# A change to a kernel

A Trainium2 kernel in raw Bass. Each change is traced through the code before it is run; then its result is given, and at the end why.

## The kernel

This version passes the check below.

~~~python
import concourse.bass as bass
from concourse import mybir
from contextlib import ExitStack
import itertools
def dlrm_tower(nc, dense, ids, tables, w1, b1, w2, b2, w3, out):
    fp32, f32r = mybir.dt.float32, mybir.dt.float32r
    fp16, i32, u8 = mybir.dt.float16, mybir.dt.int32, mybir.dt.uint8
    ALU = mybir.AluOpType
    ACT = mybir.ActivationFunctionType
    P = 128
    B, D = dense.shape
    NF = len(tables)
    F = NF + 1
    FP = 32
    TILES = B // P
    SUPER = TILES // 2
    SB = 2 * P
    N1, N2 = w1.shape[1], w2.shape[1]
    PAIRS = F * (F - 1) // 2
    ZC = 3
    ZB = 3
    ZN = [F - 1 - i for i in range(0, F - 1, ZB)]
    ZAT = [ZB * sum(ZN[:b]) for b in range(len(ZN))]
    ZK = ZB * sum(ZN) // ZC
    assert ZK * ZC == ZB * sum(ZN) and ZK <= P
    QUADS = P // 4
    LOOKUPS = [[5, 16], [1, 2], [7, 8], [10, 11]]
    ONEHOT = [f for group in LOOKUPS for f in group]
    GROUPS = [[0, 3, 6, 9], [12, 13, 14, 15], [20, 22, 24, NF], [17, 18, 19], [21, 23, 25], [4]]
    GATHERED = [f for group in GROUPS for f in group if f != NF]
    SLOTS = GATHERED + [NF]
    ROW_BATCH, ROW_BYTES = 16, 4 * D
    BY_ROW, BY_ROW_TILES = 21, [(2, 0), (3, 0), (4, 1), (5, 1), (7, 0)]
    BATCHES = 3
    def by_row(s, t, f):
        return f == BY_ROW and (s, t) in BY_ROW_TILES
    DENSE_GROUP = [NF in group for group in GROUPS].index(True)
    ROW_GROUP = [BY_ROW in group for group in GROUPS].index(True)
    PARTS = [[0, 1, 2], [3], [4], [5]]
    def gathers_of(s, t, part):
        return [f for g in PARTS[part] for f in GROUPS[g] if f != NF and not by_row(s, t, f)]
    def gathers_until(s, t, part):
        return sum(len(gathers_of(u, t, part)) for u in range(s + 1))
    DENSE_SLOT = SLOTS.index(NF)
    NG, NO = len(GATHERED), len(ONEHOT)
    NT = NO + 1
    ROWS = tables[ONEHOT[0]].shape[0]
    CH = 8
    RP = ROWS // CH
    RS = RP // 16 * 16
    NL = len(LOOKUPS)
    AT = [sum(len(x) for x in LOOKUPS[:g]) for g in range(NL)]
    HOTS = 2
    HALF = NO // 2
    assert AT[NL // 2] == HALF
    RING = 3
    assert (SUPER - 2) % RING == 0
    def slot(phase, t):
        return (2 * phase + t) % RING
    def first_tile(phase):
        return 0 if slot(phase, 0) < slot(phase, 1) else 1
    W1Z_RUNS = []
    row = 0
    for i in range(F - 1):
        at, left = ZAT[i // ZB] + i % ZB * ZN[i // ZB], F - 1 - i
        while left:
            n = min(left, ZK - at % ZK)
            W1Z_RUNS.append((at // ZK, at % ZK, row, n))
            at, row, left = at + n, row + n, left - n
    PIECES = []
    for c in range(ZC):
        stop = next(b + 1 for b in range(len(ZN)) if ZAT[b] + ZB * ZN[b] >= (c + 1) * ZK)
        PIECES.append(range(PIECES[-1].stop if PIECES else 0, stop))
    GP = 8
    QG = QUADS // GP
    GW, GC = 3 * FP + F, F - 1
    assert QG * 4 * GC <= 512
    assert sorted(ONEHOT + SLOTS) == list(range(F)) and all(tables[f].shape[0] == ROWS for f in ONEHOT)
    ROWT = [[("rows", t, g) for g in range(len(GROUPS))] for t in range(2)]
    PER, FILLS = 2 * len(GROUPS), 3
    assert PER % FILLS == 0
    def fill_of(s, name):
        n = name[1] if name[0] == "ids" else NL + len(GROUPS) * name[1] + name[2]
        return n % FILLS, s * (PER // FILLS) + n // FILLS + 1
    ctx = ExitStack()
    with ctx:
        def sb(name, shape, dt):
            return ctx.enter_context(nc.sbuf_tensor(name, shape, dt))
        def pb(name, shape, dt):
            return ctx.enter_context(nc.psum_tensor(name, shape, dt))
        def sem(name):
            return ctx.enter_context(nc.semaphore(name))
        gather_ids = sb("gather_ids", [P, TILES, NF], i32)
        ids_rows = sb("ids_rows", [P, SB], fp16)
        row_ids = sb("row_ids", [SUPER * NT, 2, P], i32)
        rows_by_row = sb("rows_by_row", [P, 2, D], fp32)
        minus_row = sb("minus_row", [P, 1], fp32)
        first_copy = sb("first_copy", [P, 1], fp32)
        ident = sb("ident", [P, P], fp32)
        ident16 = sb("ident16", [P, P], fp16)
        table_hi = sb("table_hi", [RP, NO, CH, D], f32r)
        table_lo = sb("table_lo", [RP, NO, CH, D], f32r)
        ids_all = sb("ids_all", [P, NL, 2, SB], fp16)
        onehot = sb("onehot", [RP, HOTS, CH, SB], f32r)
        rows = sb("rows", [P, 2, NG + 1, D], fp32)
        features = sb("features", [P, RING, P, FP], fp32)
        slots_flat = [features[:, i].rearrange("p c f -> p (c f)") for i in range(RING)]
        ids_half = slots_flat[0][:, 0:SB // 2].bitcast(fp16).rearrange("p (t k) -> p t k", t=2)[:, :, 0:SUPER * NT]
        scratch = sb("scratch", [P, RING * SB + 2 * ZC * ZK], fp32)
        denseT = scratch[:, 0:RING * SB].rearrange("p (r n) -> p r n", r=RING)
        z = scratch[:, RING * SB:].rearrange("p (t n) -> p t n", t=2)
        gram_sb = sb("gram_sb", [P, 2, F, QUADS], fp32)
        grams, gramsT = gram_sb[:, 0], gram_sb[:, 1]
        zT_hi = sb("zT_hi", [ZK, ZC, SB], f32r)
        zT_lo = sb("zT_lo", [ZK, ZC, SB], f32r)
        h1 = sb("h1", [P, N1 // P, SB], fp32)
        h2 = sb("h2", [P, 2, N2], fp32)
        w1z_raw = [h1[0:ZK, 0:2, :].rearrange("p a b -> p (a b)"), h1[0:ZK, 2:4, :].rearrange("p a b -> p (a b)"),
                   h2[0:ZK, :, :].rearrange("p a b -> p (a b)")]
        y = sb("y", [P, TILES], fp32)
        def place(flat, n):
            return flat[0:RP, n * CH * D:(n + 1) * CH * D].rearrange("p (k d) -> p k d", k=CH)
        rows1 = rows[:, 1].rearrange("p g d -> p (g d)")
        ROWS_PLACES, SLOT_PLACES = 2, P * FP // (CH * D)
        table_raw = ([place(rows1, n) for n in range(ROWS_PLACES)]
                     + [place(slots_flat[2], n) for n in range(SLOT_PLACES)]
                     + [place(scratch[:, RING * SB + 2 * ZC * ZK - CH * D:], 0),
                        place(gram_sb[:, :, :, :].rearrange("p a f q -> p (a f q)"), 0)])
        assert len(table_raw) == NO and DENSE_SLOT * D >= ROWS_PLACES * CH * D
        w1z_hi = sb("w1z_hi", [ZK, ZC, N1], f32r)
        w1z_lo = sb("w1z_lo", [ZK, ZC, N1], f32r)
        w1d = sb("w1d", [P, N1], fp32)
        w2_sb = sb("w2_sb", [P, N1 // P, N2], fp32)
        w3_rows = sb("w3_rows", [P, N2], fp32)
        b1_sb = sb("b1_sb", [P, N1 // P], fp32)
        b2_rows = sb("b2_rows", [P, N2], fp32)
        ids_dram = nc.dram_tensor("ids_dram", (SUPER * NT, SB), fp16, kind="Internal").ap()
        lookp = [pb(f"lookp{i}", [P, 512], fp32) for i in range(2)]
        gramp = [pb(f"gramp{i}", [P, 512], fp32) for i in range(2)]
        fillp = [pb(f"fillp{i}", [P, 512], fp32) for i in range(2)] + [gramp[0]]
        mlpp = pb("mlpp", [P, 2, 512], fp32)
        idsp = mlpp[0:SUPER * NT, 0, 0:P].bitcast(fp16)
        zp = [mlpp[0:ZK, 1, 0:ZC * P], gramp[1][0:ZK, 0:ZC * P]]
        def z_bank(s, t):
            return zp[1] if s == SUPER - 1 else zp[t]
        spare = slots_flat[[x for x in range(RING) if x not in (slot((SUPER - 1) % RING, 0), slot((SUPER - 1) % RING, 1))][0]]
        w1z = spare[0:ZK, 0:ZC * N1].rearrange("p (c n) -> p c n", c=ZC)
        zT = spare[0:ZK, ZC * N1:ZC * (N1 + SB)].rearrange("p (t c n) -> p t c n", t=2, c=ZC)
        tile_h1p = [lookp, [mlpp[:, 0, :], mlpp[:, 1, :]]]
        tile_h2p = [fillp[0][:, 0:N2], fillp[1][:, 0:N2]]
        last_gramp = [gramp[1], fillp[0], fillp[1], gramp[0]]
        last_zp = [gramp[1][0:ZK, 0:P], gramp[0][0:ZK, 0:P], gramp[1][0:ZK, P:2 * P]]
        gather_ids_loaded = sem("gather_ids_loaded")
        table_loaded = [sem(f"table_loaded{k}") for k in range(NO)]
        w1z_loaded = sem("w1z_loaded")
        w1z_zeroed = sem("w1z_zeroed")
        weights_loaded = sem("weights_loaded")
        rows_gathered = [[sem(f"rows_gathered{i}_{part}") for part in range(len(PARTS))] for i in range(2)]
        dense_loaded = [sem(f"dense_loaded{i}") for i in range(2)]
        gather_begun = sem("gather_begun")
        out_stored = sem("out_stored")
        zeroed = sem("zeroed")
        ids_rows_zeroed = sem("ids_rows_zeroed")
        ident_made = sem("ident_made")
        ident16_made = sem("ident16_made")
        ids_cast = sem("ids_cast")
        ids_transposed = sem("ids_transposed")
        ids_ready = sem("ids_ready")
        hi_ready = sem("hi_ready")
        lo_ready = sem("lo_ready")
        w1z_hi_ready = sem("w1z_hi_ready")
        w1z_lo_ready = sem("w1z_lo_ready")
        z_filled = sem("z_filled")
        zT_hi_ready = sem("zT_hi_ready")
        zT_lo_ready = sem("zT_lo_ready")
        pads_zeroed = [sem(f"pads_zeroed{i}") for i in range(RING)]
        onehot_half = sem("onehot_half")
        onehot_built = sem("onehot_built")
        looked_up = sem("looked_up")
        lookup_drained = sem("lookup_drained")
        rows_numbered = sem("rows_numbered")
        bank_filled = [sem(f"bank_filled{i}") for i in range(FILLS)]
        bank_drained = [sem(f"bank_drained{i}") for i in range(FILLS)]
        gram_filled = sem("gram_filled")
        gram_drained = sem("gram_drained")
        gram_turned = sem("gram_turned")
        z_packed = sem("z_packed")
        h1_filled = sem("h1_filled")
        h1_ready = sem("h1_ready")
        h2_filled = sem("h2_filled")
        h2_ready = sem("h2_ready")
        ids_stored = sem("ids_stored")
        row_ids_ready = sem("row_ids_ready")
        rows_by_row_loaded = [sem(f"rows_by_row_loaded{i}") for i in range(2)]
        ids_spread = [sem(f"ids_spread{i}") for i in range(2)]
        ids_shifted = sem("ids_shifted")
        y_ready = sem("y_ready")
        grams_zeroed = sem("grams_zeroed")
        gram_drained_dve = sem("gram_drained_dve")
        w1z_joined = sem("w1z_joined")
        zT_ready = sem("zT_ready")
        last_turned = sem("last_turned")
        last_packed = sem("last_packed")
        last_z_filled = sem("last_z_filled")
        last_zT_ready = sem("last_zT_ready")
        tile_h1_filled = sem("tile_h1_filled")
        tile_h1_ready = sem("tile_h1_ready")
        tile_h2_filled = sem("tile_h2_filled")
        tile_h2_ready = sem("tile_h2_ready")
        block = ctx.enter_context(nc.Block())
        def ids_half_of(half):
            return ids_all[0:RP, half * NL // 2:(half + 1) * NL // 2].rearrange("p g j c -> p (g j) c")
        def spreads_until(s):
            return sum(1 + first_tile(u % RING) for u in range(1, s + 1))
        def last_tile(s, t):
            return s * 2 + t == TILES - 1
        def gram_bank(s, t, g):
            return last_gramp[g % len(last_gramp)] if last_tile(s, t) else gramp[g % 2]
        def tile_unit(t, n):
            return tile_h1p[t][n // 2][:, n % 2 * P:(n % 2 + 1) * P]
        def wait_filled(eng, s, name):
            bank, count = fill_of(s, name)
            eng.wait_ge(bank_filled[bank], count)
            return bank
        def wait_drained(eng, s, name):
            bank, count = fill_of(s, name)
            eng.wait_ge(bank_drained[bank], count)
        def run_of(fs):
            return slice(fs[0], fs[-1] + 1, fs[1] - fs[0] if len(fs) > 1 else 1)
        dense_v = dense.rearrange("(p t) d -> p t d", t=TILES)
        @block.sync
        def _(sp):
            ids_v = ids.rearrange("(p t) f -> p t f", t=TILES)
            sp.dma_start(gather_ids[:, :, :], ids_v).then_inc(gather_ids_loaded, 16)
            def load_dense(t, tile):
                sp.dma_start(rows[:, t, DENSE_SLOT, :], dense_v[:, tile, :]).then_inc(dense_loaded[t], 16)
            for k, f in enumerate(ONEHOT):
                rows_v = tables[f].rearrange("(p k) d -> p k d", k=CH)
                if k == ROWS_PLACES:
                    sp.wait_ge(pads_zeroed[2], 1)
                elif k == NO - 1:
                    sp.wait_ge(grams_zeroed, 1)
                sp.dma_start(table_raw[k][0:RS], rows_v[0:RS]).then_inc(table_loaded[k], 16)
                sp.dma_start(table_raw[k][RS:RP], rows_v[RS:RP]).then_inc(table_loaded[k], 16)
                if k < 2:
                    load_dense(k, k)
            sp.wait_ge(ids_ready, 1)
            sp.dma_start(ids_dram, ids_rows[0:SUPER * NT, :]).then_inc(ids_stored, 16)
            sp.wait_ge(w1z_zeroed, 2)
            for c, at, row, n in W1Z_RUNS:
                sp.dma_start(w1z_raw[c][at:at + n, :], w1[row:row + n, :]).then_inc(w1z_loaded, 16)
            sp.wait_ge(ids_stored, 16)
            def spread_ids(u, half):
                sp.wait_ge(onehot_built, (u - 1) * NO + (half + 1) * HALF)
                row = ids_dram[u * NT + half * HALF:u * NT + (half + 1) * HALF, :]
                if first_tile(u % RING) == 0:
                    sp.dma_start(ids_half_of(half), bass.AP(row.tensor, row.offset, [[0, RP], [SB, HALF], [1, SB]])).then_inc(ids_spread[half], 16)
                else:
                    for t in range(2):
                        sp.dma_start(ids_half_of(half)[:, :, (1 - t) * P:(2 - t) * P],
                                     bass.AP(row.tensor, row.offset + t * P, [[0, RP], [SB, HALF], [1, P]])).then_inc(ids_spread[half], 16)
            spread_ids(1, 0)
            sp.dma_start(w1d[:, :], w1[PAIRS:PAIRS + D, :]).then_inc(weights_loaded, 16)
            sp.dma_start(w2_sb[:, :, :], w2.rearrange("(c p) n -> p c n", p=P)).then_inc(weights_loaded, 16)
            sp.dma_start(w3_rows[:, :], bass.AP(w3.tensor, w3.offset, [[0, P], [1, N2]])).then_inc(weights_loaded, 16)
            sp.dma_start(b1_sb[:, :], b1.rearrange("(c p) -> p c", p=P),
                         allow_slow_non_contiguous=True).then_inc(weights_loaded, 16)
            sp.dma_start(b2_rows[:, :], bass.AP(b2.tensor, b2.offset, [[0, P], [1, N2]])).then_inc(weights_loaded, 16)
            spread_ids(1, 1)
            def load_rows(batch):
                n, c = batch // (P // ROW_BATCH), batch % (P // ROW_BATCH) * ROW_BATCH
                s, t = BY_ROW_TILES[n]
                if n >= 2:
                    before, at = BY_ROW_TILES[n - 2]
                    wait_drained(sp, before, ROWT[at][ROW_GROUP])
                k = s * NT + NO
                _, places = nc.values_load_multi_w_load_instructions(
                    row_ids[k:k + 1, t, c:c + ROW_BATCH], engines=[mybir.EngineType.SP],
                    min_val=0, max_val=(tables[BY_ROW].shape[0] - 1) * ROW_BYTES,
                    skip_runtime_bounds_check_because="row numbers lie within their table")
                for j, place in enumerate(places):
                    sp.dma_start(rows_by_row[c + j:c + j + 1, n % 2, :].bitcast(u8),
                                 by_row_bytes[bass.ds(place, ROW_BYTES)].unsqueeze(0)).then_inc(rows_by_row_loaded[n % 2], 16)
            batches = iter(range(len(BY_ROW_TILES) * (P // ROW_BATCH)))
            by_row_bytes = tables[BY_ROW].rearrange("v d -> (v d)").bitcast(u8)
            sp.wait_ge(row_ids_ready, 1)
            for s in range(1, SUPER):
                for t in range(2):
                    wait_drained(sp, s - 1, ROWT[t][-1])
                    load_dense(t, s * 2 + t)
                    if s < SUPER - 1:
                        spread_ids(s + 1, t)
                    for batch in itertools.islice(batches, BATCHES):
                        load_rows(batch)
            assert next(batches, None) is None
            sp.wait_ge(y_ready, SUPER + 1)
            sp.dma_start(out.rearrange("(p t) o -> p (t o)", t=TILES), y[:, :]).then_inc(out_stored, 16)
            sp.wait_ge(out_stored, 16)
        WEIGHTS = 5 * 16
        @block.gpsimd
        def _(pool):
            pool.memset(ids_rows[:, :].bitcast(fp32), 0.0).then_inc(ids_rows_zeroed, 1)
            pool.wait_ge(zeroed, 1)
            pool.affine_select(out=ident[:, :], in_=ident[:, :], compare_op=ALU.not_equal, fill=1.0,
                               base=0, pattern=[[-1, P]], channel_multiplier=1).then_inc(ident_made, 1)
            pool.iota(minus_row[:, :], [[0, 1]], base=0, channel_multiplier=-CH,
                      allow_small_or_imprecise_dtypes=True).then_inc(rows_numbered, 1)
            pool.wait_ge(gather_ids_loaded, 16)
            def gather(t, s):
                pool.sem_inc(gather_begun, 1)
                for part in range(len(PARTS)):
                    for f in gathers_of(s, t, part):
                        pool.indirect_dma_start(
                            rows[:, t, SLOTS.index(f), :], None, tables[f],
                            bass.IndirectOffsetOnAxis(ap=gather_ids[:, s * 2 + t, f:f + 1], axis=0)).then_inc(rows_gathered[t][part], 16)
            gather(0, 0)
            pool.wait_ge(lo_ready, ROWS_PLACES)
            gather(1, 0)
            for s in range(1, SUPER):
                for t in range(2):
                    wait_drained(pool, s - 1, ROWT[t][-1])
                    gather(t, s)
        @block.tensor
        def _(pe):
            def open_fill(s, name):
                bank, count = fill_of(s, name)
                if not isinstance(count, int) or count > 1:
                    pe.wait_ge(bank_drained[bank], count - 1)
                return bank
            def ids_fill(it, s, g):
                bank = open_fill(it, ("ids", g))
                for j in range(len(LOOKUPS[g])):
                    row = ident16[:, bass.ds(s * NT + AT[g] + j, 1)].to_broadcast([P, P])
                    last = pe.matmul(fillp[bank][:, j * SB:(j + 1) * SB], row, ids_rows[:, :], start=True, stop=True)
                last.then_inc(bank_filled[bank], 1)
            def lookup_part(s, k, n):
                g = max(x for x in range(NL) if AT[x] <= k)
                j = k - AT[g]
                half, c0 = n // 2, n % 2 * (CH // 2)
                first = s == 0
                if n == 0:
                    pe.wait_ge(onehot_half, s * NO + k + 1)
                    if first:
                        pe.wait_ge(hi_ready, k + 1)
                    if j == 0 and not (first and g < 2):
                        pe.wait_ge(lookup_drained, s * NL + g - 1)
                elif n == 1:
                    pe.wait_ge(onehot_built, s * NO + k + 1)
                elif n == 2 and first:
                    pe.wait_ge(lo_ready, k + 1)
                table = (table_hi, table_lo)[half]
                for c in range(c0, c0 + CH // 2):
                    last = pe.matmul(lookp[g % 2][:, j * SB:(j + 1) * SB], table[:, k, c, :], onehot[:, k % HOTS, c, :],
                                     start=(half == 0 and c == 0), stop=(half == 1 and c == CH - 1))
                if n == 3:
                    last.then_inc(looked_up, 1)
            def lookup(s, g):
                for j in range(len(LOOKUPS[g])):
                    for n in range(4):
                        lookup_part(s, AT[g] + j, n)
            def rows_fill(s, t, g):
                bank = open_fill(s, ("rows", t, g))
                if fillp[bank] is gramp[0] and s + t > 0:
                    pe.wait_ge(gram_drained, (s * 2 + t) * GP - 1)
                part = [g in groups for groups in PARTS].index(True)
                if g == PARTS[part][0]:
                    pe.wait_ge(rows_gathered[t][part], 16 * gathers_until(s, t, part))
                if NF in GROUPS[g]:
                    pe.wait_ge(dense_loaded[t], (s + 1) * 16)
                for j, f in enumerate(GROUPS[g]):
                    src = rows[:, t, SLOTS.index(f), :]
                    if by_row(s, t, f):
                        n = BY_ROW_TILES.index((s, t))
                        pe.wait_ge(rows_by_row_loaded[n % 2], (n // 2 + 1) * 16 * P)
                        src = rows_by_row[:, n % 2, :]
                    last = pe.transpose(fillp[bank][:, j * D:(j + 1) * D], src, ident[:, :])
                last.then_inc(bank_filled[bank], 1)
            def z_fill(s, t):
                pe.wait_ge(z_packed, s * 2 + t + 1)
                for c in range(ZC):
                    last = pe.transpose(z_bank(s, t)[:, c * P:(c + 1) * P], z[:, t, c * ZK:(c + 1) * ZK], ident[:, :])
                last.then_inc(z_filled, 1)
            def features_ready(s, t):
                for name in ROWT[t][-FILLS:]:
                    wait_drained(pe, s, name)
                pe.wait_ge(lookup_drained, s * NL + NL)
            def gram(s, phase, t, groups):
                for g in groups:
                    if last_tile(s, t):
                        if g >= len(last_gramp):
                            n = g - len(last_gramp)
                            pe.wait_ge((gram_drained, gram_drained_dve)[n % 2], (1 - n % 2) * (s * 2 + t) * GP + n // 2 + 1)
                    elif g >= 2:
                        pe.wait_ge(gram_drained, (s * 2 + t) * GP + g - 1)
                    elif g == 0 and s + t > 0:
                        pe.wait_ge(gram_drained, (s * 2 + t) * GP)
                    bank = gram_bank(s, t, g)
                    for q in range(QG):
                        at = 4 * (g * QG + q)
                        quad = features[:, slot(phase, t), at:at + 4, :]
                        last = pe.matmul(bank[0:GW, q * 4 * GC:(q + 1) * 4 * GC],
                                         quad.rearrange("d j f -> d (j f)")[:, 0:GW], quad[:, :, 0:GC],
                                         start=True, stop=True)
                    last.then_inc(gram_filled, 1)
            def units(n):
                return mlpp[:, n // 2, n % 2 * SB:(n % 2 + 1) * SB]
            def layer1_dense(phase, half):
                for n in (2 * half, 2 * half + 1):
                    pe.matmul(units(n), w1d[:, n * P:(n + 1) * P], denseT[:, phase, :],
                              start=(n % 2 == 0), stop=False, skip_group_check=True)
            def layer1(n):
                for c in range(ZC):
                    for w, zT in ((w1z_hi, zT_hi), (w1z_hi, zT_lo), (w1z_lo, zT_hi)):
                        last = pe.matmul(units(n), w[:, c, n * P:(n + 1) * P], zT[:, c, :],
                                         start=False, stop=(c == ZC - 1 and w is w1z_lo), skip_group_check=True)
                if n % 2 == 1:
                    last.then_inc(h1_filled, 1)
            def layer2(u, t, half):
                for c in (2 * half, 2 * half + 1):
                    if t == 0 and c % 2 == 0:
                        pe.wait_ge(h1_ready, u * 2 + c // 2 + 1)
                    last = pe.matmul(mlpp[:, 0, t * N2:(t + 1) * N2], h1[:, c, t * P:(t + 1) * P], w2_sb[:, c, :],
                                     start=(c == 0), stop=(c == N1 // P - 1))
                if t == 1 and half == 1:
                    last.then_inc(h2_filled, 1)
            def tile_dense(phase, t):
                for n in range(N1 // P):
                    pe.matmul(tile_unit(t, n), w1d[:, n * P:(n + 1) * P], denseT[:, phase, t * P:(t + 1) * P],
                              start=(n % 2 == 0), stop=False, skip_group_check=True)
            def first_tile_layer1(n):
                t = 0
                if n == 0:
                    pe.wait_ge(w1z_joined, 1)
                    pe.wait_ge(zT_ready, 1)
                for c in range(ZC):
                    last = pe.matmul(tile_unit(t, n), w1z[:, c, n * P:(n + 1) * P], zT[:, t, c, :],
                                     start=False, stop=(c == ZC - 1), skip_group_check=True)
                if n % 2 == 1:
                    last.then_inc(tile_h1_filled, 1)
            def last_z_fill(c):
                pe.wait_ge(last_packed, c + 1)
                if c == 2:
                    pe.wait_ge(last_zT_ready, 1)
                pe.transpose(last_zp[c], z[:, 1, c * ZK:(c + 1) * ZK], ident[:, :]).then_inc(last_z_filled, 1)
            def last_layer1(half, chunks):
                for c in chunks:
                    if half == 0:
                        pe.wait_ge(last_zT_ready, c + 1)
                    for n in (2 * half, 2 * half + 1):
                        last = pe.matmul(tile_unit(1, n), w1z[:, c, n * P:(n + 1) * P], zT[:, 1, c, :],
                                         start=False, stop=(c == ZC - 1), skip_group_check=True)
                if ZC - 1 in chunks:
                    last.then_inc(tile_h1_filled, 1)
            def tile_layer2(t, half):
                if t == 0 and half == 0:
                    pe.wait_ge(gram_drained_dve, GP // 2)
                    pe.wait_ge(gram_drained, (TILES - 1) * GP + GP // 2)
                pe.wait_ge(tile_h1_ready, t * 2 + half + 1)
                for c in (2 * half, 2 * half + 1):
                    last = pe.matmul(tile_h2p[t], h1[:, c, t * P:(t + 1) * P], w2_sb[:, c, :],
                                     start=(c == 0), stop=(c == N1 // P - 1))
                if half == 1:
                    last.then_inc(tile_h2_filled, 1)
            def next_layer1(u):
                pe.wait_ge(h2_ready, u + 1)
            def gram_beside_lookups(s, phase, t):
                parts = [(k, n) for k in range(t * NO // 2, (t + 1) * NO // 2) for n in range(4)]
                gram(s, phase, t, (0,))
                for g in range(1, GP):
                    gram(s, phase, t, (g,))
                    for k, n in parts[2 * (g - 1):2 * g if g < GP - 1 else len(parts)]:
                        lookup_part(s + 1, k, n)
            def superblock(s, phase):
                mlp = s > 0
                ahead = s < SUPER - 1
                if mlp:
                    before = (phase - 1) % RING
                    rows_fill(s, 0, 0)
                    rows_fill(s, 0, 1)
                    layer1_dense(before, 0)
                    rows_fill(s, 0, 2)
                    z_fill(s - 1, 1)
                    for g in (3, 4, 5):
                        rows_fill(s, 0, g)
                    pe.wait_ge(zT_lo_ready, s * 2)
                    layer1_dense(before, 1)
                    for n in range(N1 // P):
                        layer1(n)
                features_ready(s, 0)
                if not ahead:
                    gram(s, phase, 0, (0, 1))
                    layer2(s - 1, 0, 0)
                    gram(s, phase, 0, (2, 3))
                    layer2(s - 1, 0, 1)
                    gram(s, phase, 0, (4, 5))
                    layer2(s - 1, 1, 0)
                    gram(s, phase, 0, (6,))
                    layer2(s - 1, 1, 1)
                    gram(s, phase, 0, (7,))
                    for g in range(3):
                        rows_fill(s, 1, g)
                    tile_dense(phase, 0)
                    next_layer1(s - 1)
                    wait_drained(pe, s, ROWT[1][DENSE_GROUP])
                    tile_dense(phase, 1)
                    z_fill(s, 0)
                    rows_fill(s, 1, 3)
                    first_tile_layer1(0)
                    first_tile_layer1(1)
                    rows_fill(s, 1, 4)
                    rows_fill(s, 1, 5)
                    first_tile_layer1(2)
                    features_ready(s, 1)
                    gram(s, phase, 1, range(GP))
                    first_tile_layer1(3)
                    tile_layer2(0, 0)
                    last_z_fill(0)
                    tile_layer2(0, 1)
                    last_z_fill(1)
                    last_layer1(0, (0,))
                    last_layer1(1, (0,))
                    last_z_fill(2)
                    last_layer1(0, (1, 2))
                    last_layer1(1, (1, 2))
                    tile_layer2(1, 0)
                    tile_layer2(1, 1)
                    return
                gram_beside_lookups(s, phase, 0)
                rows_fill(s, 1, 0)
                rows_fill(s, 1, 1)
                if mlp:
                    layer2(s - 1, 0, 0)
                rows_fill(s, 1, 2)
                if mlp:
                    layer2(s - 1, 0, 1)
                rows_fill(s, 1, 3)
                if mlp:
                    layer2(s - 1, 1, 0)
                rows_fill(s, 1, 4)
                rows_fill(s, 1, 5)
                if mlp:
                    layer2(s - 1, 1, 1)
                z_fill(s, 0)
                features_ready(s, 1)
                gram_beside_lookups(s, phase, 1)
                if mlp:
                    next_layer1(s - 1)
            pe.wait_ge(ident16_made, 1)
            pe.wait_ge(ids_cast, 1)
            for t in range(2):
                last = pe.transpose(idsp[:, t * P:(t + 1) * P], ids_half[:, t, :], ident16[:, :])
            last.then_inc(ids_transposed, 1)
            pe.wait_ge(ids_ready, 1)
            pe.wait_ge(ident_made, 1)
            for g in range(NL):
                ids_fill(0, 0, g)
            for g in range(NL - 1):
                lookup(0, g)
            for g in range(len(GROUPS)):
                rows_fill(0, 0, g)
            lookup(0, NL - 1)
            for i in range(RING):
                pe.wait_ge(pads_zeroed[i], 1)
            superblock(0, 0)
            pe.wait_ge(w1z_hi_ready, 1)
            pe.wait_ge(w1z_lo_ready, 1)
            pe.wait_ge(weights_loaded, WEIGHTS)
            for s in range(1, SUPER):
                superblock(s, s % RING)
        @block.scalar
        def _(act):
            def copy(o, i):
                return act.activation(o, i, ACT.Copy)
            def drain_rows(s, phase, t, g):
                bank = wait_filled(act, s, ("rows", t, g))
                dst = features[:, slot(phase, t)].rearrange("d (q j) f -> d f j q", j=4)
                src = fillp[bank][:, :].rearrange("d (f j q) -> d f j q", j=4, q=QUADS)
                fs = GROUPS[g]
                def copy_rows(fs):
                    if run_of(fs).step > 1 or len(fs) == 1:
                        return copy(dst[:, run_of(fs)], src[:, 0:len(fs)])
                    return copy(dst.rearrange("d f j q -> d j q f")[:, :, :, run_of(fs)],
                                src[:, 0:len(fs)].rearrange("d f j q -> d j q f"))
                if NF in fs:
                    copy_rows(fs)
                    at = fs.index(NF) * P
                    last = copy(denseT[:, phase, t * P:(t + 1) * P], fillp[bank][:, at:at + P])
                else:
                    last = copy_rows(fs)
                last.then_inc(bank_drained[bank], 1)
            def drain_gram(s, t, g):
                act.wait_ge(gram_filled, s * (2 * GP) + GP * t + g + 1)
                if s + t + g == 0:
                    act.wait_ge(grams_zeroed, 1)
                for j in range(4):
                    at = slice(FP * j, FP * j + F)
                    src = gram_bank(s, t, g)[at, 0:QG * 4 * GC].rearrange("f (q c) -> f c q", q=QG)
                    last = copy(grams[at, 0:GC, g * QG:(g + 1) * QG], src[:, j * GC:(j + 1) * GC])
                last.then_inc(gram_drained, 1)
            def drain_ids(it, g):
                bank = wait_filled(act, it, ("ids", g))
                n = len(LOOKUPS[g]) * SB
                act.activation(ids_all[:, g].rearrange("p j c -> p (j c)")[:, 0:n], fillp[bank][:, 0:n], ACT.Identity,
                               bias=minus_row[:, :]).then_inc(bank_drained[bank], 1)
            def drain_lookup(s, phase, g):
                act.wait_ge(looked_up, s * NO + AT[g] + len(LOOKUPS[g]))
                a, b = sorted((slot(phase, 0), slot(phase, 1)))
                dst = features[:, a:b + 1:b - a][:, :, :, run_of(LOOKUPS[g])]
                n = len(LOOKUPS[g])
                copy(dst, lookp[g % 2][:, 0:n * SB].rearrange("d (f t c) -> d t c f", f=n, t=2)).then_inc(lookup_drained, 1)
            def high_z(s, t):
                act.wait_ge(z_filled, s * 2 + t + 1)
                copy(zT_hi[:, :, t * P:(t + 1) * P],
                     zp[t].rearrange("k (c n) -> k c n", c=ZC)).then_inc(zT_hi_ready, 1)
            def copy_z(s, t):
                act.wait_ge(z_filled, s * 2 + t + 1)
                copy(zT[:, t], z_bank(s, t).rearrange("k (c n) -> k c n", c=ZC)).then_inc(zT_ready, 1)
            def tile_relu1(t, half):
                act.wait_ge(tile_h1_filled, t * 2 + half + 1)
                for n in (2 * half, 2 * half + 1):
                    last = act.activation(h1[:, n, t * P:(t + 1) * P], tile_unit(t, n),
                                          ACT.Relu, bias=b1_sb[:, n:n + 1])
                last.then_inc(tile_h1_ready, 1)
            def relu1(u, half):
                act.wait_ge(h1_filled, u * 2 + half + 1)
                for n in (2 * half, 2 * half + 1):
                    last = act.activation(h1[:, n, :], mlpp[:, half, n % 2 * SB:(n % 2 + 1) * SB],
                                          ACT.Relu, bias=b1_sb[:, n:n + 1])
                last.then_inc(h1_ready, 1)
            def high_w1z():
                act.wait_ge(w1z_loaded, 16 * len(W1Z_RUNS))
                for c in range(ZC):
                    last = copy(w1z_hi[:, c], w1z_raw[c])
                last.then_inc(w1z_hi_ready, 1)
            def drain_grams(s, t, groups):
                if groups[0] == 0 and s + t > 0:
                    act.wait_ge(gram_turned, s * 2 + t)
                for g in groups:
                    drain_gram(s, t, g)
            def superblock(s, phase):
                mlp = s > 0
                ahead = s < SUPER - 1
                after = (phase + 1) % RING
                if mlp:
                    for g in range(3):
                        drain_rows(s, phase, 0, g)
                    high_z(s - 1, 1)
                    for g in (3, 4, 5):
                        drain_rows(s, phase, 0, g)
                    relu1(s - 1, 0)
                    relu1(s - 1, 1)
                else:
                    high_w1z()
                drain_grams(s, 0, range(GP))
                if ahead:
                    drain_lookup(s + 1, after, 0)
                    drain_lookup(s + 1, after, 1)
                for g in range(3):
                    drain_rows(s, phase, 1, g)
                if not ahead:
                    copy_z(s, 0)
                drain_rows(s, phase, 1, 3)
                if not ahead:
                    tile_relu1(0, 0)
                drain_rows(s, phase, 1, 4)
                drain_rows(s, phase, 1, 5)
                if ahead:
                    high_z(s, 0)
                    drain_grams(s, 1, range(0, 6))
                    drain_lookup(s + 1, after, 2)
                    drain_grams(s, 1, range(6, GP))
                    drain_lookup(s + 1, after, 3)
                else:
                    drain_grams(s, 1, range(0, GP, 2))
                    tile_relu1(0, 1)
                    for c in range(ZC):
                        act.wait_ge(last_z_filled, c + 1)
                        copy(zT[:, 1, c, :], last_zp[c]).then_inc(last_zT_ready, 1)
                    tile_relu1(1, 0)
                    tile_relu1(1, 1)
            act.wait_ge(rows_numbered, 1)
            copy(first_copy[:, :], minus_row[:, :])
            act.wait_ge(ids_transposed, 1)
            act.wait_ge(ids_rows_zeroed, 1)
            copy(ids_rows[0:SUPER * NT, :].rearrange("k (t q j) -> k t j q", j=4, q=QUADS),
                 idsp.rearrange("k (t j q) -> k t j q", j=4, q=QUADS)).then_inc(ids_ready, 1)
            for k in range(NO):
                act.wait_ge(table_loaded[k], 32)
                copy(table_hi[:, k], table_raw[k]).then_inc(hi_ready, 1)
                if k in AT:
                    drain_ids(0, AT.index(k))
                if k == 1:
                    act.activation(row_ids[:, :, :], idsp.rearrange("k (t c) -> k t c", t=2), ACT.Copy,
                                   scale=float(ROW_BYTES)).then_inc(row_ids_ready, 1)
                if k in (3, 5):
                    drain_lookup(0, 0, k // 2 - 1)
            drain_lookup(0, 0, NL - 2)
            for g in range(len(GROUPS)):
                drain_rows(0, 0, 0, g)
            drain_lookup(0, 0, NL - 1)
            act.wait_ge(lo_ready, NO)
            superblock(0, 0)
            act.wait_ge(w1z_lo_ready, 1)
            for s in range(1, SUPER):
                superblock(s, s % RING)
        @block.vector
        def _(dve):
            def build(s, k):
                g = max(x for x in range(NL) if AT[x] <= k)
                j = k - AT[g]
                if s == 0:
                    if j == 0:
                        wait_drained(dve, 0, ("ids", g))
                elif k % HALF == 0:
                    dve.wait_ge(ids_spread[k // HALF], spreads_until(s) * 16)
                    numbers = ids_half_of(k // HALF).rearrange("p k c -> p (k c)")
                    dve.tensor_scalar(numbers, numbers, minus_row[0:RP, :], None, ALU.add).then_inc(ids_shifted, 1)
                    dve.wait_ge(ids_shifted, (s - 1) * 2 + k // HALF + 1)
                if k >= HOTS:
                    dve.wait_ge(looked_up, s * NO + k - HOTS + 1)
                elif k == 0 and s > 0:
                    dve.wait_ge(looked_up, s * NO)
                for c in range(CH):
                    last = dve.tensor_scalar(onehot[:, k % HOTS, c, :], ids_all[0:RP, g, j, :],
                                             float(c), None, ALU.is_equal)
                    if c == CH // 2 - 1:
                        last.then_inc(onehot_half, 1)
                        dve.wait_ge(onehot_half, s * NO + k + 1)
                last.then_inc(onehot_built, 1)
                dve.wait_ge(onehot_built, s * NO + k + 1)
            def turn(columns):
                flat = slice(columns.start * FP, columns.stop * FP)
                return dve.transpose(gramsT[:, :, :].rearrange("p g f -> p (g f)")[:, flat],
                                     grams[:, :, :].rearrange("p g q -> p (g q)")[:, flat])
            def pack_blocks(t, blocks):
                flat = gramsT[:, :, :].rearrange("p g f -> p (g f)")
                for b in blocks:
                    n, at = ZN[b], ZB * b * FP + ZB * b + 1
                    rows_b = bass.AP(flat.tensor, flat.offset + at, [flat.ap[0], [FP + 1, ZB], [1, n]])
                    last = dve.tensor_copy(z[:, t, ZAT[b]:ZAT[b] + ZB * n].rearrange("p (r n) -> p r n", r=ZB), rows_b)
                return last
            def pack(s, t):
                dve.wait_ge(gram_drained, (s * 2 + t + 1) * GP)
                if s + t > 0:
                    dve.wait_ge(z_packed, s * 2 + t)
                turn(range(0, GC)).then_inc(gram_turned, 1)
                dve.wait_ge(gram_turned, s * 2 + t + 1)
                if s > 0:
                    dve.wait_ge(z_filled, s * 2 + t - 1)
                pack_blocks(t, range(len(ZN))).then_inc(z_packed, 1)
            def pack_last():
                dve.wait_ge(gram_drained, (TILES - 1) * GP + GP // 2)
                dve.wait_ge(gram_drained_dve, GP // 2)
                dve.wait_ge(z_packed, TILES - 1)
                dve.wait_ge(z_filled, TILES - 2)
                for c, blocks in enumerate(PIECES):
                    turn(range(blocks.start * ZB, min(blocks.stop * ZB, GC))).then_inc(last_turned, 1)
                    dve.wait_ge(last_turned, c + 1)
                    pack_blocks(1, blocks).then_inc(last_packed, 1)
            def low_z(s, t):
                dve.wait_ge(zT_hi_ready, s * 2 + t + 1)
                dve.tensor_tensor(zT_lo[:, :, t * P:(t + 1) * P], zp[t].rearrange("k (c n) -> k c n", c=ZC),
                                  zT_hi[:, :, t * P:(t + 1) * P], ALU.subtract).then_inc(zT_lo_ready, 1)
            def layer3(u):
                dve.wait_ge(h2_filled, u + 1)
                bias = bass.AP(b2_rows[:, :].tensor, b2_rows[:, :].offset, [b2_rows[:, :].ap[0], [0, 2], [1, N2]])
                dve.tensor_tensor(h2[:, :, :], mlpp[:, 0, :].rearrange("p (t n) -> p t n", t=2), bias,
                                  ALU.add).then_inc(h2_ready, 1)
                dve.wait_ge(h2_ready, u + 1)
                for t in range(2):
                    last = dve.scalar_tensor_tensor(h2[:, t, :], h2[:, t, :], 0.0, w3_rows[:, :], ALU.max, ALU.mult,
                                                    accum_out=y[:, bass.ds(u * 2 + t, 1)])
                last.then_inc(y_ready, 1)
            def low_w1z():
                dve.wait_ge(w1z_hi_ready, 1)
                for c in range(ZC):
                    last = dve.tensor_tensor(w1z_lo[:, c], w1z_raw[c], w1z_hi[:, c], ALU.subtract)
                last.then_inc(w1z_lo_ready, 1)
            def join_w1z():
                for c in range(ZC):
                    last = dve.tensor_tensor(w1z[:, c], w1z_hi[:, c], w1z_lo[:, c], ALU.add)
                last.then_inc(w1z_joined, 1)
            def drain_gram(g):
                dve.wait_ge(gram_filled, (TILES - 1) * GP + g + 1)
                for j in range(4):
                    at = slice(FP * j, FP * j + F)
                    src = last_gramp[g % len(last_gramp)][at, 0:QG * 4 * GC].rearrange("f (q c) -> f c q", q=QG)
                    last = dve.tensor_copy(grams[at, 0:GC, g * QG:(g + 1) * QG], src[:, j * GC:(j + 1) * GC])
                last.then_inc(gram_drained_dve, 1)
            def tile_layer3(t):
                dve.wait_ge(y_ready, SUPER - 1 + t)
                dve.wait_ge(tile_h2_filled, t + 1)
                dve.tensor_tensor(h2[:, t, :], tile_h2p[t], b2_rows[:, :], ALU.add).then_inc(tile_h2_ready, 1)
                dve.wait_ge(tile_h2_ready, t + 1)
                dve.scalar_tensor_tensor(h2[:, t, :], h2[:, t, :], 0.0, w3_rows[:, :], ALU.max, ALU.mult,
                                         accum_out=y[:, TILES - 2 + t:TILES - 1 + t]).then_inc(y_ready, 1)
            def superblock(s):
                mlp, ahead = s > 0, s < SUPER - 1
                if mlp:
                    low_z(s - 1, 1)
                if not ahead:
                    join_w1z()
                    layer3(s - 1)
                    pack(s, 0)
                    for g in range(1, GP, 2):
                        drain_gram(g)
                    pack_last()
                    tile_layer3(0)
                    tile_layer3(1)
                    return
                build(s + 1, 0)
                build(s + 1, 1)
                if not mlp:
                    low_w1z()
                build(s + 1, 2)
                build(s + 1, 3)
                pack(s, 0)
                build(s + 1, 4)
                low_z(s, 0)
                build(s + 1, 5)
                if mlp:
                    layer3(s - 1)
                build(s + 1, 6)
                build(s + 1, 7)
                pack(s, 1)
            dve.memset(ident[:, :], 0.0).then_inc(zeroed, 1)
            dve.wait_ge(ident_made, 1)
            dve.tensor_copy(ident16[:, :], ident[:, :]).then_inc(ident16_made, 1)
            dve.wait_ge(ident16_made, 1)
            def zero_pads(i):
                dve.memset(features[:, i, :, F:FP], 0.0).then_inc(pads_zeroed[i], 1)
            zero_pads(2)
            dve.memset(gramsT[:, GC, :], 0.0)
            dve.memset(grams[:, :, :], 0.0).then_inc(grams_zeroed, 1)
            dve.wait_ge(gather_ids_loaded, 16)
            for k, f in enumerate(ONEHOT + [BY_ROW]):
                last = dve.tensor_copy(ids_half[:, :, k::NT], gather_ids[:, :, f].rearrange("p (s t) -> p t s", t=2))
            last.then_inc(ids_cast, 1)
            dve.memset(h1[:, :, :], 0.0).then_inc(w1z_zeroed, 1)
            dve.memset(h2[:, :, :], 0.0).then_inc(w1z_zeroed, 1)
            zero_pads(1)
            def split(k):
                dve.wait_ge(hi_ready, k + 1)
                dve.tensor_tensor(table_lo[:, k], table_raw[k], table_hi[:, k], ALU.subtract).then_inc(lo_ready, 1)
            dve.wait_ge(ids_transposed, 1)
            zero_pads(0)
            for k in range(NO):
                split(k)
                build(0, k)
            superblock(0)
            for s in range(1, SUPER):
                superblock(s)
_TABLES = [f"tbl_{i}" for i in range(26)]
_INS = ["r_dense_x", "ids"] + _TABLES + ["W_top1", "b_top1", "W_top2", "b_top2", "W_top3"]
def kernel(**inputs):
    import numpy as _np
    import concourse.bacc as _bacc
    from concourse import mybir as _mybir
    from concourse.bass_utils import run_bass_kernel_spmd as _run
    nc = _bacc.Bacc("TRN2", target_bir_lowering=False, num_devices=1)
    arrays, args = {}, {}
    for name in _INS:
        a = _np.ascontiguousarray(inputs[name])
        arrays[f"in_{name}"] = a
        args[name] = nc.dram_tensor(f"in_{name}", a.shape, _mybir.dt.from_np(a.dtype), kind="ExternalInput").ap()
    out = nc.dram_tensor("out_y", (arrays["in_r_dense_x"].shape[0], 1), _mybir.dt.float32, kind="ExternalOutput").ap()
    dlrm_tower(nc, args["r_dense_x"], args["ids"], [args[n] for n in _TABLES],
               args["W_top1"], args["b_top1"], args["W_top2"], args["b_top2"], args["W_top3"], out)
    r = _run(nc, [arrays], core_ids=[0])
    return r.results[0]["out_y"]
~~~

## The check

Each version is built for the chip and then run in the instruction-level simulator with its race detector on. The run must end, and the outputs must be finite and agree with the reference within bounds. A version can fail by a data race, a semaphore race, a deadlock, NaN or inf, wrong values, a read of memory that it has not written, or a refusal by the build. The simulator fills memory that was never written with NaN and refuses most reads of bytes that still belong to an earlier tile.

## Change 1, to the kernel above

~~~diff
--- before.py
+++ after.py
@@ -26,12 +26,12 @@
     QUADS = P // 4
     LOOKUPS = [[5, 16], [1, 2], [7, 8], [10, 11]]
     ONEHOT = [f for group in LOOKUPS for f in group]
-    GROUPS = [[0, 3, 6, 9], [12, 13, 14, 15], [20, 22, 24, NF], [17, 18, 19], [21, 23, 25], [4]]
+    GROUPS = [[12, 13, 14, 15], [17, 18, 19, 20], [21, 22, 23, 24], [25, NF], [0, 3, 6, 9], [4]]
     GATHERED = [f for group in GROUPS for f in group if f != NF]
     SLOTS = GATHERED + [NF]
     ROW_BATCH, ROW_BYTES = 16, 4 * D
-    BY_ROW, BY_ROW_TILES = 21, [(2, 0), (3, 0), (4, 1), (5, 1), (7, 0)]
-    BATCHES = 3
+    BY_ROW, BY_ROW_TILES = 9, [(2, 0), (3, 0), (4, 1), (5, 1), (7, 0)]
+    BATCHES = [3, 3, 4] * 4 + [0, 0]
     def by_row(s, t, f):
         return f == BY_ROW and (s, t) in BY_ROW_TILES
     DENSE_GROUP = [NF in group for group in GROUPS].index(True)
@@ -246,9 +246,6 @@
                     load_dense(k, k)
             sp.wait_ge(ids_ready, 1)
             sp.dma_start(ids_dram, ids_rows[0:SUPER * NT, :]).then_inc(ids_stored, 16)
-            sp.wait_ge(w1z_zeroed, 2)
-            for c, at, row, n in W1Z_RUNS:
-                sp.dma_start(w1z_raw[c][at:at + n, :], w1[row:row + n, :]).then_inc(w1z_loaded, 16)
             sp.wait_ge(ids_stored, 16)
             def spread_ids(u, half):
                 sp.wait_ge(onehot_built, (u - 1) * NO + (half + 1) * HALF)
@@ -260,13 +257,16 @@
                         sp.dma_start(ids_half_of(half)[:, :, (1 - t) * P:(2 - t) * P],
                                      bass.AP(row.tensor, row.offset + t * P, [[0, RP], [SB, HALF], [1, P]])).then_inc(ids_spread[half], 16)
             spread_ids(1, 0)
+            sp.wait_ge(w1z_zeroed, 2)
+            for c, at, row, n in W1Z_RUNS:
+                sp.dma_start(w1z_raw[c][at:at + n, :], w1[row:row + n, :]).then_inc(w1z_loaded, 16)
+            spread_ids(1, 1)
             sp.dma_start(w1d[:, :], w1[PAIRS:PAIRS + D, :]).then_inc(weights_loaded, 16)
             sp.dma_start(w2_sb[:, :, :], w2.rearrange("(c p) n -> p c n", p=P)).then_inc(weights_loaded, 16)
             sp.dma_start(w3_rows[:, :], bass.AP(w3.tensor, w3.offset, [[0, P], [1, N2]])).then_inc(weights_loaded, 16)
             sp.dma_start(b1_sb[:, :], b1.rearrange("(c p) -> p c", p=P),
                          allow_slow_non_contiguous=True).then_inc(weights_loaded, 16)
             sp.dma_start(b2_rows[:, :], bass.AP(b2.tensor, b2.offset, [[0, P], [1, N2]])).then_inc(weights_loaded, 16)
-            spread_ids(1, 1)
             def load_rows(batch):
                 n, c = batch // (P // ROW_BATCH), batch % (P // ROW_BATCH) * ROW_BATCH
                 s, t = BY_ROW_TILES[n]
@@ -288,10 +288,10 @@
                 for t in range(2):
                     wait_drained(sp, s - 1, ROWT[t][-1])
                     load_dense(t, s * 2 + t)
+                    for batch in itertools.islice(batches, BATCHES[2 * (s - 1) + t]):
+                        load_rows(batch)
                     if s < SUPER - 1:
                         spread_ids(s + 1, t)
-                    for batch in itertools.islice(batches, BATCHES):
-                        load_rows(batch)
             assert next(batches, None) is None
             sp.wait_ge(y_ready, SUPER + 1)
             sp.dma_start(out.rearrange("(p t) o -> p (t o)", t=TILES), y[:, :]).then_inc(out_stored, 16)
@@ -500,11 +500,11 @@
                     for g in range(3):
                         rows_fill(s, 1, g)
                     tile_dense(phase, 0)
+                    rows_fill(s, 1, 3)
+                    z_fill(s, 0)
                     next_layer1(s - 1)
                     wait_drained(pe, s, ROWT[1][DENSE_GROUP])
                     tile_dense(phase, 1)
-                    z_fill(s, 0)
-                    rows_fill(s, 1, 3)
                     first_tile_layer1(0)
                     first_tile_layer1(1)
                     rows_fill(s, 1, 4)
@@ -556,9 +556,11 @@
                 ids_fill(0, 0, g)
             for g in range(NL - 1):
                 lookup(0, g)
-            for g in range(len(GROUPS)):
+            for g in range(3):
                 rows_fill(0, 0, g)
             lookup(0, NL - 1)
+            for g in range(3, len(GROUPS)):
+                rows_fill(0, 0, g)
             for i in range(RING):
                 pe.wait_ge(pads_zeroed[i], 1)
             superblock(0, 0)
@@ -657,13 +659,13 @@
                     drain_lookup(s + 1, after, 1)
                 for g in range(3):
                     drain_rows(s, phase, 1, g)
+                drain_rows(s, phase, 1, 3)
                 if not ahead:
                     copy_z(s, 0)
-                drain_rows(s, phase, 1, 3)
+                drain_rows(s, phase, 1, 4)
+                drain_rows(s, phase, 1, 5)
                 if not ahead:
                     tile_relu1(0, 0)
-                drain_rows(s, phase, 1, 4)
-                drain_rows(s, phase, 1, 5)
                 if ahead:
                     high_z(s, 0)
                     drain_grams(s, 1, range(0, 6))
@@ -695,9 +697,11 @@
                 if k in (3, 5):
                     drain_lookup(0, 0, k // 2 - 1)
             drain_lookup(0, 0, NL - 2)
-            for g in range(len(GROUPS)):
+            for g in range(3):
                 drain_rows(0, 0, 0, g)
             drain_lookup(0, 0, NL - 1)
+            for g in range(3, len(GROUPS)):
+                drain_rows(0, 0, 0, g)
             act.wait_ge(lo_ready, NO)
             superblock(0, 0)
             act.wait_ge(w1z_lo_ready, 1)
~~~

### Trace

**Step 1. The diff in order.**
- `GROUPS` is re-dealt. This touches `SLOTS`, `rows`, the fill banks and the runs in `features`. `DENSE_GROUP` becomes 3 and `ROW_GROUP` becomes 4.
- `BY_ROW` goes from 21 to 9, and `BATCHES` becomes a list indexed by `2 * (s - 1) + t`.
- On SP, the w1z loads move after `spread_ids(1, 0)`. `spread_ids(1, 1)` moves ahead of the weight loads.
- On SP, `load_rows` moves ahead of `spread_ids(s + 1, t)`.
- PE, last superblock: `rows_fill(s, 1, 3)` and `z_fill(s, 0)` move ahead of `next_layer1`, the dense wait and `tile_dense(phase, 1)`.
- PE and ACT at s=0: the last lookup and its drain move between row groups 2 and 3.
- ACT, last superblock: group 3 is drained before `copy_z`, and groups 4 and 5 before `tile_relu1(0, 0)`.

**Step 2. Sets and slots.** `GATHERED` is 12,13,14,15,17,18,19,20,21,22,23,24,25,0,3,6,9,4, which is 18 features, so `DENSE_SLOT` is 18 as before. With the eight of `ONEHOT` this covers 0..26, so the sorted assert holds. With D=128, 18*128=2304 covers the 2048 floats of two table places, so the dense load into `rows[:, 1]` slot 18 misses them. `gather(1, 0)` still waits `lo_ready` 2 before it overwrites slots 0..15.

**Step 3. Does each group form a valid run?** `run_of` gives steps 1, 1, 1, 1, 3 and 1 (a single for [4]). [25, NF] is the slice 25..27 with step 1, so columns 25 and 26 are written and the pads from 27 are left alone. It takes the contiguous path with `src[:, 0:2]`. The dense copy reads `at = 1 * P`, columns 128..255, which the second transpose of that fill wrote. The widest group is still four features, 512 columns, one bank. The operands have the same dims as before with shorter counts.

**Step 4. Fill banks.** Fill n = 4 + 6t + g. At t=0, groups 0..5 use banks 1,2,0,1,2,0, and t=1 (n=10..15) repeats that. This depends on g only, so the counts are unchanged. Groups 1 and 4 land in `gramp[0]` and wait `gram_drained` at (2s+t)*8-1, which covers g=6, that bank's last even group. Gram 0 then follows `features_ready`, which waits for the last three fills, one per bank. This closes for every s.

**Step 5. Is `denseT` ready for its readers now that its group is 3?** `ROWT[t][-FILLS:]` is groups 3, 4 and 5, so `features_ready(7, 0)` covers t=0 before `tile_dense(phase, 0)`. For t=1, `wait_drained(pe, s, ROWT[1][DENSE_GROUP])` waits for group 3, and the diff puts its `rows_fill` earlier on PE, so PE does not wait for its own later fill. `layer1_dense(before, ...)` follows `features_ready(s-1, 1)`.

**Step 6. Gather counts.** Part 0 has 12 gathers per tile, part 1 has one (25), part 2 has four or three, part 3 has one. `gathers_until` uses the same functions as the issue loop, so by-row tiles drop one from part 2 on both sides. PE waits at groups 0, 3, 4 and 5, the first of each part, and always for the full total. The next gather into a slot follows the drain of `ROWT[t][-1]`, filled after every other group.

**Step 7. By-row batches.** The five tiles need 5*8=40 batches. The list sums to 10*4=40, with 14 entries for s=1..7, matching the tile (7, 0) and the assert on SUPER. Cumulative counts are 3,6,10,13,16,20,23,26,30,33,36,40,40,40.
- Tile (2,0), batches 0..7, is complete at index 2, that is s=2, t=0. The SP wait there is for s=1 drains.
- Tile (3,0), batches 8..15, is complete at index 4, s=3, t=0.
- Tile (4,1), batches 16..23, is complete at index 7, s=4, t=1.
- Tile (5,1), 24..31, is complete at index 9. Tile (7,0), 32..39, at index 11, s=6, t=1.

Each finishes in a slot whose drain waits are all on earlier superblocks, so they form no cycle with PE.

**Step 8. Reuse of `rows_by_row`.** Batch 16 (index 5) waits for group 4 of (2,0), batch 24 (index 7) for (3,0), and batch 32 (index 9) for (4,1). SP has by then waited for the last drain of s=4, t=1, so this returns. `ROW_GROUP` is 4, the group that holds 9. Each tile adds 128*16=2048, and PE waits 2048, 4096 or 6144 by n//2+1; the next user's increments begin only after the drain, so they cannot meet the earlier wait.

**Step 9. Whose ids feed the addresses?** `ONEHOT + [BY_ROW]` fills column NO with the ids of 9, `row_ids` scales them by 512, and `by_row_bytes` reads `tables[BY_ROW]`. All follow the name. Table 9's size is not printed; an id above 2048 would lose exactness in fp16. No printed line shows it differs from the others, so this remains a small open risk.

**Step 10. SP reorder.** `spread_ids(1, 0)` waits `onehot_built` 4, and `spread_ids(1, 1)` waits 8. Builds 0..7 need tables, ids, lookups and hi/lo splits, none of which needs w1z or weights. So SP reaches the weights. `w1z_zeroed` is still waited for before the w1z loads, and ACT needs w1z only in superblock 0. `ids_stored` still precedes the first spread. In the loop, `spread_ids(s+1, t)` after the row loads serves builds of s+1, and the row loads do not depend on those.

**Step 11. s=0 interleave.** PE runs lookups 0..2, rows 0..2, lookup 3, rows 3..5; ACT drains in that same order. Rows 0..2 need only ids drains, done in ACT's table loop. Lookup 3 waits `lookup_drained` 2, met at k=5. Row 3 needs bank 1 drained twice, by row 0, which ACT does before lookup 3's drain. That drain needs `looked_up` 8, and PE supplies it without needing it. Columns are disjoint, and gram 0 still waits for `lookup_drained` 4.

**Step 12. Last superblock.** `z_fill(7, 0)` writes `gramp[1]`; it waits `z_packed` 15, which follows all eight gram drains, including g=7 in that bank. DVE reaches `pack(7, 0)` after `layer3(6)`, which needs only layer2, already issued. `rows_fill(7, 1, 3)` needs group 0 of t=1 drained, and ACT does that first. ACT then drains 3 and runs `copy_z`; PE waits `zT_ready` in `first_tile_layer1(0)`, which also orders that read before the last tile's gram 0 in `gramp[1]`. `tile_dense(phase, 1)` still follows `next_layer1`, so `mlpp` bank 0 has been read. ACT's drains 4 and 5 come after fills that need groups 1 and 2 only, so the postponed `tile_relu1(0, 0)` blocks nobody. It reads `lookp[0]`, while units 2 and 3 write `lookp[1]`.

**Step 13. Weighing.** No fault was found on the printed lines. The riskiest access is the moved z transpose into `gramp[1]`, closed by `pe.wait_ge(z_packed, s * 2 + t + 1)` before it and `pe.wait_ge(zT_ready, 1)` after it. The residual doubt is table 9's ids. The forecast is a pass.

Verdict before the run: it passes the check (chance of passing: 88 in 100).

### Result

The version passed the check.

## Why change 1 passed

A near version deadlocked:

~~~text
DeadlockException: Deadlock detected!
simulate(): machine quiescent with 46 timeline(s) still parked — deadlock:
  core 0 I-2158: parked on SemWait { wait: SyncWait { sync_type: semaphore, id: 167, ant_name: Some("y_ready"), wait_mode: sem_ge_imm, wait_value: Some(9), wait_reg: None }, receive_overhead_ns: 0 }
  core 0 I-5839: parked on SemWait { wait: SyncWait { sync_type: semaphore, id: 150, ant_name: Some("bank_drained1"), wait_mode: sem_ge_imm, wait_value: Some(33), wait_reg: None }, receive_overhead_ns: 29 }
[cut]
~~~

From that version to this one:

~~~diff
--- before.py
+++ after.py
@@ -501,9 +501,9 @@
                         rows_fill(s, 1, g)
                     tile_dense(phase, 0)
+                    rows_fill(s, 1, 3)
+                    z_fill(s, 0)
                     next_layer1(s - 1)
                     wait_drained(pe, s, ROWT[1][DENSE_GROUP])
                     tile_dense(phase, 1)
-                    z_fill(s, 0)
-                    rows_fill(s, 1, 3)
                     first_tile_layer1(0)
                     first_tile_layer1(1)
@@ -660,11 +660,11 @@
                 for g in range(3):
                     drain_rows(s, phase, 1, g)
+                drain_rows(s, phase, 1, 3)
                 if not ahead:
                     copy_z(s, 0)
-                drain_rows(s, phase, 1, 3)
+                drain_rows(s, phase, 1, 4)
+                drain_rows(s, phase, 1, 5)
                 if not ahead:
                     tile_relu1(0, 0)
-                drain_rows(s, phase, 1, 4)
-                drain_rows(s, phase, 1, 5)
                 if ahead:
                     high_z(s, 0)
~~~

The easiest place to break is the last superblock on PE. Regrouping puts `NF` in group 3, so `DENSE_GROUP` rises from 2 to 3. `wait_drained(pe, s, ROWT[1][DENSE_GROUP])` then waits for ACT to drain a bank that PE itself must first fill.

In the passing version `rows_fill(s, 1, 3)` stands above that wait. PE issues the fill, ACT's `drain_rows(s, phase, 1, 3)` meets `bank_filled`, and its increment releases PE.

In the near version `rows_fill(s, 1, 3)` stands below the wait. For s=7, t=1, g=3, n is 4+6+3=13, so the bank is 1 and the count is 7*4+4+1=33. The message shows I-5839 parked on `bank_drained1` at 33; it names no engine, but on the printed lines only PE waits for that semaphore at that count, first at this wait. I-2158, on `y_ready` at 9, fits SP's final `SUPER + 1` wait and would be a consequence.

Before the change `NF` was in group 2, and the `for g in range(3)` fills before the wait covered it.

The deciding rule comes from the code: one engine's stream cannot wait on a drain whose fill stands later in that stream. The message agrees. The listed PE hunk removes the cycle by itself on the printed lines (not run alone).

On a chip. No chip run of this version is shown, and a pass in the simulator leaves that open.

The trace in hindsight. The forecast was right. Step 5 decided it: the fill of group 3 is earlier on PE, "so PE does not wait for its own later fill". Step 13 ranks the z transpose as riskiest instead.

Step 3 is false in "shorter counts": group 4 grew from 3 features to 4, while group 3 shrank from 3 to 2.

Step 11 is false in "Rows 0..2 need only ids drains": group 0 also waits `rows_gathered[0][0]` at 16*12=192.

Step 12 is false in "need groups 1 and 2 only": fills 4 and 5 also wait on gathers, and on PE they follow `first_tile_layer1(0)`, which waits `w1z_joined` and `zT_ready`.

Step 9 left table 9's ids open; the pass settles that for the checked inputs.

To carry over. When features are regrouped and an engine's wait is indexed by a group number such as `DENSE_GROUP`, recompute that number and, where that same engine issues the fill it depends on, check that the fill stands before the wait in its stream.
